# A change to a kernel

A Trainium2 kernel in raw Bass. Each change is traced through the code before it is run; then its result is given, and at the end why.

## The inputs

From the reference program:

~~~python
kernel_name = 'mk_xattn_seq_d4_seqx_r4_9c9aa0'
~~~

The reference program's inputs, by name, type and shape:

~~~text
x: float32 [8, 100, 512]
ctx_2048: float32 [8, 361, 512]
mask_BxS2_ik0: int32 [8, 361]
mask_Bx1xSxS2_ff0: float32 [8, 1, 100, 361]
L0_xattn_q_w: float32 [512, 512]
L0_xattn_q_b: float32 [512]
L0_xattn_kv_w: float32 [512, 1024]
L0_xattn_kv_b: float32 [1024]
L0_xattn_out_w: float32 [512, 512]
L0_xattn_out_b: float32 [512]
L0_xattn_postnorm_w: float32 [512]
L0_xattn_mlp_w1: float32 [512, 2048]
L0_xattn_mlp_b1: float32 [2048]
L0_xattn_mlp_w2: float32 [2048, 512]
L0_xattn_mlp_b2: float32 [512]
L1_xattn_ln1_w: float32 [512]
L1_xattn_ln1_b: float32 [512]
L1_xattn_ln2_w: float32 [512]
L1_xattn_ln2_b: float32 [512]
L1_xattn_maa_x: float32 [512]
L1_xattn_maa_w: float32 [512]
L1_xattn_maa_k: float32 [512]
L1_xattn_maa_v: float32 [512]
L1_xattn_maa_r: float32 [512]
L1_xattn_maa_g: float32 [512]
L1_xattn_maa_w1: float32 [512, 160]
L1_xattn_maa_w2: float32 [5, 32, 512]
L1_xattn_time_decay: float32 [512]
L1_xattn_decay_w1: float32 [512, 64]
L1_xattn_decay_w2: float32 [64, 512]
L1_xattn_faaaa: float32 [32, 16, 1]
L1_xattn_Wr: float32 [512, 512]
L1_xattn_Wk: float32 [512, 512]
L1_xattn_Wv: float32 [512, 512]
L1_xattn_Wg: float32 [512, 512]
L1_xattn_Wo: float32 [512, 512]
L1_xattn_gn_w: float32 [512]
L1_xattn_gn_b: float32 [512]
L1_xattn_fmaa_k: float32 [512]
L1_xattn_fmaa_r: float32 [512]
L1_xattn_fWk: float32 [512, 512]
L1_xattn_fWr: float32 [512, 512]
L1_xattn_fWv: float32 [512, 512]
L2_xattn_ln1_scale: float32 [512]
L2_xattn_ln1_offset: float32 [512]
L2_xattn_wq1: float32 [512, 2048]
L2_xattn_bq1: float32 [2048]
L2_xattn_wk1: float32 [512, 2048]
L2_xattn_bk1: float32 [2048]
L2_xattn_wv1: float32 [512, 2048]
L2_xattn_bv1: float32 [2048]
L2_xattn_wo1: float32 [2048, 512]
L2_xattn_bo1: float32 [512]
L2_xattn_bias_k1: float32 [1, 1, 16, 128]
L2_xattn_bias_v1: float32 [1, 1, 16, 128]
L2_xattn_ln2_scale: float32 [512]
L2_xattn_ln2_offset: float32 [512]
L2_xattn_wq2: float32 [512, 2048]
L2_xattn_bq2: float32 [2048]
L2_xattn_wk2: float32 [512, 2048]
L2_xattn_bk2: float32 [2048]
L2_xattn_wv2: float32 [512, 2048]
L2_xattn_bv2: float32 [2048]
L2_xattn_wo2: float32 [2048, 512]
L2_xattn_bo2: float32 [512]
L2_xattn_bias_k2: float32 [1, 1, 16, 128]
L2_xattn_bias_v2: float32 [1, 1, 16, 128]
L2_xattn_ln_mlp_scale: float32 [512]
L2_xattn_ln_mlp_offset: float32 [512]
L2_xattn_w_fc1: float32 [512, 2048]
L2_xattn_b_fc1: float32 [2048]
L2_xattn_w_fc2: float32 [2048, 512]
L2_xattn_b_fc2: float32 [512]
L3_xattn_Wq: float32 [512, 512]
L3_xattn_bq: float32 [512]
L3_xattn_Wk: float32 [512, 128]
L3_xattn_bk: float32 [128]
L3_xattn_Wv: float32 [512, 128]
L3_xattn_bv: float32 [128]
L3_xattn_Wo: float32 [512, 512]
L3_xattn_bo: float32 [512]
L3_xattn_gamma: float32 [512]
L3_xattn_beta: float32 [512]
~~~

## The kernel

This version passes the check below. Parts that the changes do not touch are left out, as marked.

~~~python
from contextlib import ExitStack
import concourse.bass as bass
from concourse import mybir
F32 = mybir.dt.float32
F32R = mybir.dt.float32r
I32 = mybir.dt.int32
ALU = mybir.AluOpType
ACT = mybir.ActivationFunctionType
AX = mybir.AxisListType
P = 128
B, L, D = 8, 100, 512
S = 361
# ... lines 13 to 145 left out
def layer0_attention(nc, k, ins, ctx, attT):
# ... lines 147 to 150 left out
    RING = 8
    TURN, ATTEND = 3, 4
# ... lines 153 to 171 left out
    BANKS = 2
# ... lines 173 to 175 left out
    with ExitStack() as own:
# ... lines 177 to 183 left out
        mask_add = [sb(f"mask_add{s}", [L, N0]) for s in range(2)]
# ... lines 185 to 193 left out
        probs = [sb(f"probs{i}", [L, N0]) for i in range(RING)]
# ... lines 195 to 198 left out
        work = [own.enter_context(nc.psum_tensor(f"work{i}", [P, 512], F32)) for i in range(BANKS)]
        ps_scores = [own.enter_context(nc.psum_tensor(f"scores{i}", [P, 512], F32)) for i in range(QUAD0)]
# ... lines 201 to 214 left out
        keys_done, keys_copied = sem("l0_keys_done"), sem("l0_keys_copied")
        values_done, values_copied = sem("l0_values_done"), sem("l0_values_copied")
# ... lines 217 to 220 left out
        shifted = sem("l0_shifted")
# ... lines 222 to 228 left out
        def bank(kind, b, j):
            return work[number[kind, b, j] % BANKS]
        def wait_evacuated(eng, kind, b, j):
# ... lines 232 to 235 left out
            elif kind == "k":
                eng.wait_ge(keys_copied, KT * b + j + 1)
            else:
                eng.wait_ge(values_copied, NT0 * b + j + 1)
# ... lines 240 to 279 left out
        def _(pool):
            k.sems.clear_ended(pool)
            pool.memset(hcat[:, 3, :], 0.0).then_inc(padded, 1)
            for h in range(HEADS):
                pool.wait_ge(inverted, h + 1)
                p, column_ = probs[h % RING], h % (2 * H0)
# ... lines 286 to 288 left out
        def _(pe):
# ... lines 290 to 324 left out
            def scores(b, m):
                s, h = b % 2, b * H0 + m * QUAD0
                pe.wait_ge(q_copied, b + 1)
                pe.wait_ge(keys_copied, KT * b + m + 1)
                for i in range(QUAD0):
                    if h + i >= QUAD0:
                        pe.wait_ge(shifted, h + i - QUAD0 + 1)
                    rows = slice(DH0 * i, DH0 * (i + 1))
                    pe.matmul(ps_scores[i][0:L, 0:N0], qT[s][rows, m, :], keysT[s][rows, m, :], start=True, stop=True
                              ).then_inc(scored, 1)
            def turn(h):
# ... lines 336 to 338 left out
                for j in range(NT0):
                    mm = pe.transpose(ps_probsT[0:T0, j * L:(j + 1) * L], probs[h % RING][:, j * T0:(j + 1) * T0],
                                      k.ident[0:L, 0:L])
                mm.then_inc(turned, 1)
            def attend(b, m):
                h = b * H0 + m * QUAD0
                if m == 0:
                    pe.wait_ge(values_copied, NT0 * (b + 1))
# ... lines 347 to 358 left out
            for g in range(HEADS + ATTEND):
# ... lines 360 to 364 left out
                if 0 <= g - TURN < HEADS:
                    turn(g - TURN)
                for u in units[1:]:
                    unit(*u)
                h = g - ATTEND
# ... lines 370 to 372 left out
        def _(act):
            def evacuate(kind, b, j):
# ... lines 375 to 382 left out
                elif kind == "k":
# ... lines 384 to 386 left out
                    act.activation(keysT[s][:, j, :], src[:, 0:N0], ACT.Identity, scale=1.0 / DH0,
                                   bias=keys_bias[:, j:j + 1]).then_inc(keys_copied, 1)
# ... lines 389 to 403 left out
            for g in range(HEADS + ATTEND):
                if g < HEADS:
                    act.wait_ge(shifted, g + 1)
                    column_ = g % (2 * H0)
                    act.activation(probs[g % RING][:], probs[g % RING][:], ACT.Exp, scale=-1.0,
                                   bias=neg_max[:, column_:column_ + 1], accum_out=sums[:, column_:column_ + 1]
                                   ).then_inc(exped, 1)
                h = g - TURN
# ... lines 412 to 416 left out
                h = g - ATTEND
# ... lines 418 to 423 left out
        def _(dve):
            def evacuate(kind, b, j):
# ... lines 426 to 436 left out
                elif kind == "v":
# ... lines 438 to 440 left out
                    dve.tensor_tensor(values[s][:, j, :], src[0:T0, :], v_bias[0:T0, 1:2 * D:2], ALU.add
                                      ).then_inc(values_copied, 1)
            def build_mask(b):
                dve.wait_ge(mask_loaded, 16 * (b + 1))
                if b >= 2:
                    dve.wait_ge(shifted, H0 * (b - 1))
                dve.tensor_scalar(mask_add[b % 2][:, 0:S], mask_i[:], 0, MASKED, ALU.is_equal, ALU.mult
# ... lines 448 to 461 left out
            for s in range(2):
                dve.memset(mask_add[s][:, S:S + L], 0.0)
                last = dve.memset(mask_add[s][:, S + L:N0], MASKED)
# ... lines 465 to 476 left out
            for g in range(HEADS + ATTEND):
                if g < HEADS:
# ... lines 479 to 484 left out
                    dve.tensor_tensor_reduce(probs[g % RING][:], ps_scores[g % QUAD0][0:L, 0:N0], mask_add[b % 2][:],
                                             -1.0, 3e38, ALU.add, ALU.min, neg_max[:, column_:column_ + 1]
                                             ).then_inc(shifted, 1)
                if 1 <= g <= HEADS:
                    invert(g - 1)
                h = g - TURN
# ... lines 491 to 514 left out
        before = self.first[stage] + j - len(self.banks)
# ... lines 516 to 529 left out
def psum_banks(nc, ctx, name, n):
    return [ctx.enter_context(nc.psum_tensor(f"{name}{i}", [P, 512], F32)) for i in range(n)]
# ... lines 532 to 564 left out
def statistics_semaphores(nc, k, ctx):
    k.stat_sem = {n: ctx.enter_context(nc.semaphore(f"norm_{n}")) for n in
                  ("summed", "aggregated", "shifted", "inverted", "normed")}
    k.norms = 0
def norm_half_dve(dve, k, src, dst, stats, eps, half, n):
# ... lines 570 to 581 left out
    dve.tensor_scalar(stats.shifted[:, r], stats.mean_var[:, r, 1], eps, None, ALU.add).then_inc(sem["shifted"], 1)
# ... lines 583 to 587 left out
def invert_half_pool(pool, k, stats, half, n):
    r = slice(4 * half, 4 * half + 4)
    pool.wait_ge(k.stat_sem["shifted"], n + 1)
    pool.tensor_tensor(stats.inverse[:, r], stats.shifted[:, r], k.minus_half[0:L, 0:4], ALU.pow
                       ).then_inc(k.stat_sem["inverted"], 1)
def norm_stats(nc, ctx, name):
    def sb(what, shape):
        return ctx.enter_context(nc.sbuf_tensor(f"{name}_{what}", shape, F32))
# ... lines 596 to 598 left out
    stats.shifted = sb("shifted", [L, B])
    stats.inverse = sb("inverse", [L, B])
    return stats
def norm_features(nc, k, ctx, name, dst, scale, offset, eps, split=None, state=None, add_row=None):
# ... lines 603 to 606 left out
    with ExitStack() as own:
# ... lines 608 to 610 left out
        tiles = Tiles(k, name, psum_banks(nc, own, f"{name}_ps", 8), [("T", 2 * KT, "ad")])
# ... lines 612 to 658 left out
def mlp(nc, k, ctx, name, hT, w1, w2, bias1, func):
# ... lines 660 to 668 left out
    with ExitStack() as own:
# ... lines 670 to 675 left out
        banks = psum_banks(nc, own, f"{name}_ps", UP)
        sums = psum_banks(nc, own, f"{name}_sums", KT)
        ps_token = psum_banks(nc, own, f"{name}_token", 1)
# ... lines 679 to 837 left out
def layer0_output(nc, k, ins, ctx, attT, split):
    with ExitStack() as own:
# ... lines 840 to 851 left out
        tiles = Tiles(k, "l0o", psum_banks(nc, own, "l0o_ps", 8),
# ... lines 853 to 957 left out
def layer1_mixing(nc, k, ins, ctx, xa, T):
    with ExitStack() as own:
# ... lines 960 to 985 left out
        tiles = Tiles(k, "l1m", psum_banks(nc, own, "l1m_ps", 8), stages)
# ... lines 987 to 1255 left out
def layer1_output(nc, k, ins, ctx, T, yT):
    with ExitStack() as own:
# ... lines 1258 to 1267 left out
        tiles = Tiles(k, "l1o", psum_banks(nc, own, "l1o_ps", 8),
# ... lines 1269 to 1319 left out
                tiles.wait_out(pool, "own", [j])
# ... lines 1321 to 1334 left out
                tiles.wait_filled(dve, "own", j)
                dve.tensor_tensor(tile_of(square, j), tiles.bank("own", j)[:, 0:HALF], tile_of(T["v"], j), ALU.mult
                                  ).then_inc(tiles.emptied["d"], 1)
# ... lines 1338 to 1350 left out
def layer1_channel_mix(nc, k, ins, ctx, xc):
    with ExitStack() as own:
# ... lines 1353 to 1365 left out
        tiles = Tiles(k, "l1c", psum_banks(nc, own, "l1c_ps", 8),
# ... lines 1367 to 1471 left out
def layer2_attention(nc, k, ins, ctx, layer, hT):
    w = {n: ins[f"L2_xattn_{n}{layer}"] for n in WEIGHTS2}
    W = G2 * DH2
    with ExitStack() as own:
# ... lines 1476 to 1492 left out
        probs = [sb(f"p{i}", [L, N2]) for i in range(4)]
# ... lines 1494 to 1498 left out
        work = psum_banks(nc, own, f"work2_{layer}_", 3)
        ps_scores = psum_banks(nc, own, f"scores2_{layer}_", 2)
        ps_turned = psum_banks(nc, own, f"turned2_{layer}_", 2)
        ps_o = psum_banks(nc, own, f"o2_{layer}_", 1)[0]
# ... lines 1503 to 1535 left out
        assert TILES2 % len(work) == 0
        def bank(*tile):
            return work[ROUND_TILES.index(tile) % len(work)]
# ... lines 1539 to 1558 left out
        def _(pool):
# ... lines 1560 to 1563 left out
            for i in range(4):
                last = pool.memset(probs[i][:, N2 - 1:N2], 0.0)
# ... lines 1566 to 1580 left out
        def _(pe):
# ... lines 1582 to 1584 left out
            with pe.Fori(0, N_GROUPS) as group:
                with pe.Fori(0, HALVES) as half:
                    r = HALVES * group + half
                    def start_tile(*tile):
                        wait_copied(pe, r, ROUND_TILES.index(tile) - len(work))
# ... lines 1590 to 1592 left out
                    def keys(c, j):
# ... lines 1594 to 1612 left out
                    def scores(x):
# ... lines 1614 to 1620 left out
                        pe.matmul(ps_scores[x % 2][0:L, 0:KEYS2], qT[:, j, c * L:(c + 1) * L], keysT[c % 2][:, j, :],
                                  start=True, stop=True).then_inc(scored, 1)
                    def turn(x):
                        pe.wait_ge(scaled, at(r, UNITS, x))
                        pe.wait_ge(turned_copied, at(r, UNITS, x - 2))
                        for n in range(NT2):
                            mm = pe.transpose(ps_turned[x % 2][0:T2, n * L:(n + 1) * L],
                                              probs[x % 4][:, n * T2:(n + 1) * T2], k.ident[0:L, 0:L])
# ... lines 1629 to 1659 left out
                    for j in range(G2):
                        keys(0, j)
                        if j < NT2:
                            value_tile(0, j)
                    for x in range(UNITS + 1):
# ... lines 1665 to 1667 left out
                        if c + 1 < QUAD:
                            keys(c + 1, j)
# ... lines 1670 to 1679 left out
        def _(act):
# ... lines 1681 to 1687 left out
            with act.Fori(0, N_GROUPS) as group:
# ... lines 1689 to 1697 left out
                with act.Fori(0, HALVES) as half:
# ... lines 1699 to 1711 left out
                    for x in range(UNITS + 1):
                        c, j = unit_of(x)
                        if x < UNITS:
                            act.wait_ge(maxed, at(r, UNITS, x))
                            act.wait_ge(turned, at(r, UNITS, x - 4))
                            act.activation(probs[x % 4][:, 0:KEYS2], ps_scores[x % 2][0:L, 0:KEYS2], ACT.Exp,
# ... lines 1718 to 1727 left out
        def _(dve):
# ... lines 1729 to 1735 left out
            with dve.Fori(0, N_GROUPS) as group:
# ... lines 1737 to 1741 left out
                with dve.Fori(0, HALVES) as half:
# ... lines 1743 to 1762 left out
                    for x in range(UNITS + 1):
                        c, j = unit_of(x)
                        if x < UNITS:
                            dve.wait_ge(scored, at(r, UNITS, x))
                            dve.tensor_reduce(neg_max[:, x:x + 1], ps_scores[x % 2][0:L, 0:KEYS2], AX.X, ALU.max,
# ... lines 1768 to 1771 left out
                            p = probs[x % 4][:, 0:KEYS2]
# ... lines 1773 to 1784 left out
            hT = Split(own, nc, f"l2_hT{layer}", [P, KT, B * L])
            with ExitStack() as inner:
                whole = inner.enter_context(nc.sbuf_tensor(f"l2_whole{layer}", [P, KT, B * L], F32))
                norm_features(nc, k, ctx, f"l2ln{layer}", whole,
                              f"L2_xattn_ln{layer}_scale", f"L2_xattn_ln{layer}_offset", 1e-5, split=hT,
                              add_row=ins[f"L2_xattn_bo{layer}"])
            layer2_attention(nc, k, ins, ctx, layer, hT)
    with ExitStack() as own:
        hT = Split(own, nc, "l2_hTm", [P, KT, B * L])
        with ExitStack() as inner:
            whole = inner.enter_context(nc.sbuf_tensor("l2_whole_m", [P, KT, B * L], F32))
            norm_features(nc, k, ctx, "l2lnm", whole, "L2_xattn_ln_mlp_scale", "L2_xattn_ln_mlp_offset", 1e-5,
                          split=hT, add_row=ins["L2_xattn_b_fc2"])
        mlp(nc, k, ctx, "l2mlp", hT, ins["L2_xattn_w_fc1"], ins["L2_xattn_w_fc2"], "L2_xattn_b_fc1", ACT.Gelu)
H3, KV3, Q3, DH3 = 32, 8, 4, 16
T3, NT3 = 121, 3
N3 = T3 * NT3
def layer3_queries(nc, k, ins, ctx, queries):
    with ExitStack() as own:
        own.callback(k.sems.end_phase)
        Wq = own.enter_context(nc.sbuf_tensor("Wq3", [P, KT, D], F32))
        Wq_grouped = own.enter_context(nc.sbuf_tensor("Wq3_grouped", [P, KT, Q3, P], F32))
        xT = own.enter_context(nc.sbuf_tensor("xT3", [P, KT, B * L], F32))
        whole = own.enter_context(nc.sbuf_tensor("queries_whole", [P, Q3, B * L], F32))
        tiles = Tiles(k, "l3q", psum_banks(nc, own, "l3q_ps", 8),
                      [("xT", 2 * KT, "ad"), ("q", HALVES * Q3, "da")])
        loaded = k.sems.take("l3q_loaded")
        grouped = k.sems.take("l3q_grouped")
        rounded = k.sems.take("l3q_rounded")
        block = own.enter_context(nc.Block())
        @block.sync
        def _(sp):
            load_features(sp, Wq, ins["L3_xattn_Wq"], loaded)
        @block.gpsimd
        def _(pool):
            k.sems.clear_ended(pool)
        @block.tensor
        def _(pe):
            turn_tokens(pe, k, tiles, "xT", k.X, lambda b: None)
            pe.wait_ge(grouped, KT)
            for half in range(HALVES):
                tiles.wait_out(pe, "xT", range(half * KT, (half + 1) * KT))
                for g in range(Q3):
                    j = half * Q3 + g
                    tiles.wait_free(pe, "q", j)
                    for t in range(KT):
                        mm = pe.matmul(tiles.bank("q", j)[:, 0:HALF], Wq_grouped[:, t, g, :], half_tokens(xT, t, half),
                                       start=(t == 0), stop=(t == KT - 1))
                    mm.then_inc(tiles.filled, 1)
        @block.scalar
        def _(act):
            for j in tiles.mine("a", "xT"):
                tiles.wait_filled(act, "xT", j)
                act.activation(half_tokens(xT, j % KT, j // KT), tiles.bank("xT", j)[:, 0:HALF], ACT.Copy
                               ).then_inc(tiles.emptied["a"], 1)
            for j in tiles.mine("a", "q"):
                tiles.wait_filled(act, "q", j)
                act.activation(half_tokens(whole, j % Q3, j // Q3), tiles.bank("q", j)[:, 0:HALF], ACT.Identity,
                               bias=column(k, "L3_xattn_bq", j % Q3)).then_inc(tiles.emptied["a"], 1)
            round_tiles(act, tiles, "q", queries, whole, rounded)
        @block.vector
        def _(dve):
            for j in tiles.mine("d", "xT"):
                tiles.wait_filled(dve, "xT", j)
                dve.tensor_copy(half_tokens(xT, j % KT, j // KT), tiles.bank("xT", j)[:, 0:HALF]
                                ).then_inc(tiles.emptied["d"], 1)
            dve.wait_ge(loaded, 16)
            for t in range(KT):
                dve.tensor_copy(Wq_grouped[:, t].rearrange("p g (v d) -> p g v d", v=KV3),
                                Wq[:, t, :].rearrange("p (v g d) -> p g v d", v=KV3, g=Q3)).then_inc(grouped, 1)
            for j in tiles.mine("d", "q"):
                tiles.wait_filled(dve, "q", j)
                dve.tensor_scalar(half_tokens(whole, j % Q3, j // Q3), tiles.bank("q", j)[:, 0:HALF],
                                  column(k, "L3_xattn_bq", j % Q3), None, ALU.add).then_inc(tiles.emptied["d"], 1)
            split_tiles(dve, queries, whole, rounded)
def layer3_attention(nc, k, ins, ctx, queries, attT):
    BLOCKS = 3
    PAIRS = KV3 // 2
    R = 2 * DH3
    EVEN = N3 + N3 % 2
# ... lines 1865 to 1876 stand in the diff
        e, x = divmod(x, GROUP)
        m, g = divmod(x, Q3)
        return b, e, m, g
    with ExitStack() as own:
        own.callback(k.sems.end_phase)
        def sb(name, shape, dt=F32):
            return own.enter_context(nc.sbuf_tensor(name, shape, dt))
        def sem(name):
            return k.sems.take(name)
        Wk = sb("Wk3", [P, KT, P])
        Wv = sb("Wv3", [P, KT, P])
        v_bias = sb("v_bias3", [P, P])
        head_rows = sb("head_rows", [P, KV3])
        ones = sb("ones3", [T3, 2, R])
        cT = [sb(f"cT3_{s}", [P, KT, N3]) for s in range(2)]
        cT_parts = [sb(f"cT3_{part}", [P, KT, S]) for part in ("hi", "lo")]
        mask_add = [sb(f"mask3_{s}", [L, N3]) for s in range(2)]
        q_heads = [sb(f"q_heads3_{s}", [BLOCKS * R, KV3, Q3, L], F32R) for s in range(2)]
        q_batch = [sb(f"q_batch3_{s}", [P, 2, Q3, L]) for s in range(2)]
        keysT = sb("keysT3", [P, N3])
        keys_hi = sb("keys_hi3", [P, N3], F32R)
        keys = [sb(f"keys3_{s}", [BLOCKS * R, PAIRS, EVEN], F32R) for s in range(2)]
        values = [sb(f"values3_{s}", [T3, NT3, PAIRS, 2, R]) for s in range(2)]
        probs = [sb(f"probs3_{i}", [L, N3]) for i in range(PROBS)]
# ... lines 1901 to 1908 stand in the diff
        padded = sem("padded3")
        rows_ready = sem("head_rows_ready")
        cT_loaded = sem("cT3_loaded")
        cT_summed = sem("cT3_summed")
        mask_loaded = [sem(f"mask3_loaded{s}") for s in range(2)]
        keys_done, values_done = sem("keys_done3"), sem("values_done3")
        keys_copied = sem("keys_copied3")
        keys_rounded = sem("keys_rounded3")
        hi_stacked = sem("hi_stacked3")
        lo_stacked = sem("lo_stacked3")
        values_copied = sem("values_copied3")
        q_loaded = sem("q_loaded3")
        headed = sem("headed3")
        scored = sem("scored3")
        shifted = sem("shifted3")
        exped = sem("exped3")
        turned = sem("turned3")
        copied_act, copied_dve = sem("copied_act3"), sem("copied_dve3")
        attended = sem("attended3")
        inverted = sem("inverted3")
        att_copied = sem("att_copied3")
        def wait_probsT(eng, h):
            eng.wait_ge(copied_act, h // 2 + 1)
            if h:
                eng.wait_ge(copied_dve, (h + 1) // 2)
        def probsT_of(h):
            b, e, m, g = head_of(h)
            return probsT[h // GROUP % 2][m][:, :, g * L:(g + 1) * L]
        block = own.enter_context(nc.Block())
        @block.sync
        def _(sp):
            load_features(sp, Wk, ins["L3_xattn_Wk"], loaded)
            load_features(sp, Wv, ins["L3_xattn_Wv"], loaded)
            sp.dma_start(v_bias[:], ins["L3_xattn_bv"].partition_broadcast(P)).then_inc(loaded, 16)
            sp.wait_ge(padded, 1)
            for b in range(B):
                s = b % 2
                if b >= 2:
                    sp.wait_ge(headed, BLOCKS * PAIRS * (b - 1))
                for n, part in enumerate((queries.hi, queries.lo)):
                    sp.dma_start(q_batch[s][:, n], part[:, :, b * L:(b + 1) * L].bitcast(F32)).then_inc(q_loaded, 16)
                if b:
                    sp.wait_ge(cT_summed, b)
                for dst, part in zip(cT_parts, ("hi", "lo")):
                    sp.dma_start(dst[:], k.ctxT[part][b].bitcast(F32)).then_inc(cT_loaded, 16)
                if b >= 2:
                    sp.wait_ge(shifted, H3 * (b - 1))
                sp.dma_start(mask_add[s][:, 0:S], ins["mask_Bx1xSxS2_ff0"][b, 0]).then_inc(mask_loaded[s], 16)
        @block.gpsimd
        def _(pool):
            k.sems.clear_ended(pool)
            for s in range(2):
                pool.memset(values[s][:], 0.0)
                pool.memset(cT[s][:, :, S:N3], 0.0)
                pool.memset(keys[s][:, :, N3:EVEN].bitcast(F32), 0.0)
                pool.memset(mask_add[s][:, S:N3], MASKED)
            pool.memset(ones[:, 0, 0:DH3], 1.0)
            pool.memset(ones[:, 0, DH3:R], 0.0)
            pool.memset(ones[:, 1, 0:DH3], 0.0)
            pool.memset(ones[:, 1, DH3:R], 1.0).then_inc(padded, 1)
            pool.wait_ge(rows_ready, 1)
            for b in range(B):
                s = b % 2
                pool.wait_ge(cT_loaded, 32 * (b + 1))
                if b >= 2:
                    pool.wait_ge(values_done, b - 1)
                if b:
                    pool.wait_ge(headed, BLOCKS * PAIRS * b)
                pool.tensor_tensor(cT[s][:, :, 0:S], cT_parts[0][:], cT_parts[1][:], ALU.add).then_inc(cT_summed, 1)
                pool.wait_ge(cT_summed, b + 1)
                if b >= 2:
                    pool.wait_ge(scored, H3 * (b - 1))
                pool.wait_ge(q_loaded, 32 * (b + 1))
                for m in range(PAIRS):
                    rows = slice(R * m, R * (m + 1))
                    for block_, part in enumerate((0, 0, 1)):
                        n = BLOCKS * PAIRS * b + BLOCKS * m + block_
                        if n:
                            pool.wait_ge(headed, n)
                        pool.tensor_tensor(
                            q_heads[s][R * block_:R * (block_ + 1), 2 * m:2 * m + 2],
                            q_batch[s][rows, part].unsqueeze(1).broadcast_to([R, 2, Q3, L]),
                            head_rows[rows, 2 * m:2 * m + 2].unsqueeze(2).unsqueeze(3).broadcast_to([R, 2, Q3, L]),
                            ALU.mult).then_inc(headed, 1)
        @block.tensor
        def _(pe):
            pe.wait_ge(loaded, 48)
            def project_keys(b, t):
# ... lines 1997 to 2010 stand in the diff
                if piece == PIECES - 1:
                    mm.then_inc(values_done, 1)
            def scores(h):
                b, e, m, g = head_of(h)
                if g == 0 and e == 0:
# ... lines 2016 to 2024 stand in the diff
                if h >= 2:
                    wait_probsT(pe, h - 2)
                for j in range(NT3):
                    mm = pe.transpose(ps_turned[h % 2][0:T3, j * L:(j + 1) * L],
                                      probs[h % PROBS][:, j * T3:(j + 1) * T3], k.ident[0:L, 0:L])
                mm.then_inc(turned, 1)
            def attend(b, e, piece):
                j, part = divmod(piece, 2)
                group = 2 * b + e
                if piece == 0:
                    wait_probsT(pe, GROUP * group + GROUP - 1)
                    if e == 0:
                        pe.wait_ge(values_copied, b + 1)
                        if b:
                            pe.wait_ge(att_copied, Q3 * b)
                for m in range(PAIRS):
                    if part == 0:
                        pe.matmul(ps_att[R * m:R * (m + 1), 0:Q3 * L], values[b % 2][:, j, m, e, :],
                                  probsT[group % 2][m][:, j, :], start=(e == 0 and j == 0), stop=(e == 1 and j == NT3 - 1))
                    else:
                        mm = pe.matmul(ps_sums[R * m:R * (m + 1), 0:Q3 * L], ones[:, e, :], probsT[group % 2][m][:, j, :],
                                       start=(e == 0 and j == 0), stop=(e == 1 and j == NT3 - 1))
                if piece == PIECES - 1:
                    mm.then_inc(attended, 1)
            for t in range(KT):
                project_keys(0, t)
            for piece in range(PIECES):
                project_values(0, piece)
            for h in range(HEADS + ATTEND[1][-1] + 1 - H3):
                if h < HEADS:
                    scores(h)
                if 0 <= h - TURN < HEADS:
                    turn(h - TURN)
                b, x = divmod(h, H3)
                if b and x + H3 in ATTEND[1]:
                    attend(b - 1, 1, ATTEND[1].index(x + H3))
                if b < B and x in ATTEND[0]:
                    attend(b, 0, ATTEND[0].index(x))
                if b + 1 < B:
                    if 0 <= x - KEYS < KT:
                        project_keys(b + 1, x - KEYS)
                    if x in VALUES:
                        project_values(b + 1, VALUES.index(x))
        @block.scalar
        def _(act):
            def copy_keys(b):
                act.wait_ge(keys_done, b + 1)
                if b:
                    act.wait_ge(lo_stacked, PAIRS * b)
                act.activation(keysT[:], work[0][:, 0:N3], ACT.Identity, bias=column(k, "L3_xattn_bk")
                               ).then_inc(keys_copied, 1)
            def round_keys(b):
                act.wait_ge(keys_copied, b + 1)
                act.activation(keys_hi[:], keysT[:], ACT.Copy).then_inc(keys_rounded, 1)
            def stack_pair(b, m, copy):
                if copy == 0:
                    act.wait_ge(keys_rounded, b + 1)
                rows = slice(2 * R * copy, 2 * R * copy + R)
                act.activation(keys[b % 2][rows, m, 0:N3], keysT[R * m:R * (m + 1), :], ACT.Copy).then_inc(hi_stacked, 1)
            copy_keys(0)
            round_keys(0)
            for m in range(PAIRS):
                for copy in range(2):
                    stack_pair(0, m, copy)
            for h in range(HEADS + TURN):
                if h < HEADS:
                    act.wait_ge(shifted, h + 1)
                    act.activation(probs[h % PROBS][:], probs[h % PROBS][:], ACT.Exp, bias=neg_max[:, h % H3:h % H3 + 1],
                                   scale=-1.0).then_inc(exped, 1)
                x = h - TURN
                if x >= 0 and x % 2 == 0:
                    act.wait_ge(turned, x + 1)
                    if x >= 2 * GROUP:
                        act.wait_ge(attended, x // GROUP - 1)
                    act.activation(probsT_of(x), ps_turned[x % 2][0:T3, 0:NT3 * L].rearrange("p (j l) -> p j l", j=NT3),
                                   ACT.Copy).then_inc(copied_act, 1)
                b, x = divmod(h, H3)
                if b + 1 < B:
                    if x == KEYS_COPY:
                        copy_keys(b + 1)
                    if x == KEYS_COPY + 1:
                        round_keys(b + 1)
                    if x in STACK:
                        stack_pair(b + 1, *divmod(STACK.index(x), 2))
        @block.vector
        def _(dve):
            dve.tensor_scalar(head_rows[:], k.head_of[:], DH3 ** -0.5, None, ALU.mult).then_inc(rows_ready, 1)
            dve.wait_ge(loaded, 48)
            dve.wait_ge(padded, 1)
            def copy_values(b, e):
                if e == 0:
                    dve.wait_ge(values_done, b + 1)
                    if b >= 2:
                        dve.wait_ge(attended, 2 * (b - 1))
                src = work[1][0:T3, 0:NT3 * P].rearrange("p (j m e d) -> p j m e d", j=NT3, m=PAIRS, e=2)
                bias = v_bias[0:T3, :].rearrange("p (m e d) -> p m e d", m=PAIRS, e=2)
                for j in range(NT3):
                    last = dve.tensor_tensor(values[b % 2][:, j, :, e, e * DH3:(e + 1) * DH3], src[:, j, :, e, :],
                                             bias[:, :, e, :], ALU.add)
                if e == 1:
                    last.then_inc(values_copied, 1)
            def stack_pair(b, m):
                dve.wait_ge(keys_rounded, b + 1)
                rows = slice(R * m, R * (m + 1))
                dve.tensor_tensor(keys[b % 2][R:2 * R, m, 0:N3], keysT[rows, :], keys_hi[rows, :].bitcast(F32), ALU.subtract
                                  ).then_inc(lo_stacked, 1)
            def copy_attended(b, g):
                if g == 0:
                    dve.wait_ge(attended, 2 * (b + 1))
                columns = slice(g * L, (g + 1) * L)
                dve.reciprocal(inverse[:, columns], ps_sums[:, columns]).then_inc(inverted, 1)
                dve.wait_ge(inverted, Q3 * b + g + 1)
                dve.tensor_tensor(attT[:, g, b * L:(b + 1) * L], ps_att[:, columns], inverse[:, columns], ALU.mult
                                  ).then_inc(att_copied, 1)
            for e in range(2):
                copy_values(0, e)
            for m in range(PAIRS):
                stack_pair(0, m)
            for h in range(HEADS + DIVIDE + 2 * Q3):
                b, x = divmod(h, H3)
                if h < HEADS:
                    if x == 0:
                        dve.wait_ge(mask_loaded[b % 2], 16 * (b // 2 + 1))
# ... lines 2148 to 2154 stand in the diff
                    dve.wait_ge(turned, y + 1)
                    if y >= 2 * GROUP:
                        dve.wait_ge(attended, y // GROUP - 1)
                    dve.tensor_copy(probsT_of(y), ps_turned[y % 2][0:T3, 0:NT3 * L].rearrange("p (j l) -> p j l", j=NT3)
                                    ).then_inc(copied_dve, 1)
                if b and x - DIVIDE in range(0, 2 * Q3, 2):
                    copy_attended(b - 1, (x - DIVIDE) // 2)
                if b + 1 < B:
                    if x - KEYS_COPY - 5 in range(0, 2 * PAIRS, 2):
                        stack_pair(b + 1, (x - KEYS_COPY - 5) // 2)
                    if x in (VALUES[-1] + 1, VALUES[-1] + 3):
                        copy_values(b + 1, (x - VALUES[-1]) // 2)
def layer3_output(nc, k, ins, ctx, attT, out):
    with ExitStack() as own:
        own.callback(k.sems.end_phase)
        def sb(name, shape):
            return own.enter_context(nc.sbuf_tensor(name, shape, F32))
        def sem(name):
            return k.sems.take(name)
        Wo = sb("Wo3", [P, KT, D])
        rows = {n: sb(f"{n}_row3", [L, D]) for n in ("bo", "gamma", "beta")}
        Y = sb("Y3", [L, B, D])
        stats = norm_stats(nc, own, "l3n")
        n0 = k.norms
        k.norms += HALVES
        tiles = Tiles(k, "l3o", psum_banks(nc, own, "l3o_ps", 8), [("out", B, "d")])
        loaded = sem("l3o_loaded")
        LOADS = 2 * Q3 + len(rows)
        residual = sem("l3o_residual")
        scaled = sem("l3o_scaled")
        offset = sem("l3o_offset")
        stored = sem("l3o_stored")
        block = own.enter_context(nc.Block())
        @block.sync
        def _(sp):
            rows_of = ins["L3_xattn_Wo"].rearrange("(m e g d) n -> m e d g n", m=KT, e=2, g=Q3)
            for m in range(KT):
                for e in range(2):
                    first = (2 * m + e) * DH3
                    sp.dma_start(Wo[first:first + DH3, :, :], rows_of[m, e]).then_inc(loaded, 16)
            for n, row in rows.items():
                sp.dma_start(row[:], ins[f"L3_xattn_{n}"].partition_broadcast(L)).then_inc(loaded, 16)
            for b in range(B):
                sp.wait_ge(offset, b + 1)
                sp.dma_start(out[b], Y[:, b, :]).then_inc(stored, 16)
            sp.wait_ge(stored, 16 * B)
        @block.tensor
        def _(pe):
            pe.wait_ge(loaded, LOADS * 16)
            project_tokens(pe, tiles, "out", attT, Wo, KT)
        @block.gpsimd
        def _(pool):
            k.sems.clear_ended(pool)
            pool.wait_ge(loaded, LOADS * 16)
            for b in range(B):
                pool.tensor_tensor(Y[:, b, :], k.X[:, b, :], rows["bo"][:], ALU.add).then_inc(residual, 1)
            for half in range(HALVES):
                invert_half_pool(pool, k, stats, half, n0 + half)
                for c in range(4):
                    b = 4 * half + c
                    pool.wait_ge(scaled, b + 1)
                    pool.tensor_tensor(Y[:, b, :], Y[:, b, :], rows["beta"][:], ALU.add).then_inc(offset, 1)
        @block.vector
        def _(dve):
            for half in range(HALVES):
                for c in range(4):
                    b = 4 * half + c
                    tiles.wait_filled(dve, "out", b)
                    dve.wait_ge(residual, b + 1)
                    dve.tensor_tensor(Y[:, b, :], Y[:, b, :], tiles.bank("out", b)[0:L, :], ALU.add
                                      ).then_inc(tiles.emptied["d"], 1)
                tiles.wait_out(dve, "out", [4 * half + 3])
                norm_half_dve(dve, k, Y, Y, stats, 1e-6, half, n0 + half)
                for c in range(4):
                    b = 4 * half + c
                    dve.wait_ge(k.stat_sem["normed"], 4 * n0 + b + 1)
                    dve.tensor_tensor(Y[:, b, :], Y[:, b, :], rows["gamma"][:], ALU.mult).then_inc(scaled, 1)
def layer3(nc, k, ins, ctx, out):
    with ExitStack() as own:
        attT = own.enter_context(nc.sbuf_tensor("attT3", [P, KT, B * L], F32))
# ... lines 2235 to 2271 left out
~~~

## The check

Each version is built for the chip and then run in the instruction-level simulator with its race detector on. The run must end, and the outputs must be finite and agree with the reference within bounds. A version can fail by a data race, a semaphore race, a deadlock, NaN or inf, wrong values, a read of memory that it has not written, or a refusal by the build. The simulator fills memory that was never written with NaN and refuses most reads of bytes that still belong to an earlier tile. The race detector takes semaphore waits and drains, with what follows from them, as order. Queue order serves between TensorE's matmuls and transposes, except in the row-tile case below; on another engine it does not order a compute instruction's write after an earlier compute instruction's read, whatever the distance. It also counts as data races, when nothing orders them, two engines on one PSUM bank and 32-partition quadrant, reads included; two matmuls from different row tiles of one tiling mode into one bank and quadrant; and two Pool instructions in which different Q7 cores both read or both write the same 16 partitions, the cores being counted from each operand's start partition. A wait on an engine's compute instruction covers its earlier compute instructions. Most reads of SBUF or PSUM bytes last written under another tensor's name are refused, padding included.

## Change 1, to the kernel above

~~~diff
--- before.py
+++ after.py
@@ -1865,12 +1865,13 @@
     PROBS = 8
     GROUP = PAIRS * Q3
     HEADS = B * H3
-    TURN = 3
+    TURN = 4
+    SCORES = 3
     PIECES = 2 * NT3
-    ATTEND = ([GROUP + 5 + 2 * i for i in range(PIECES)], [2 * GROUP + 4 + i for i in range(PIECES)])
-    KEYS, VALUES = 10, (14, 16, 18, 22, 24, 26)
+    ATTEND = ([GROUP + 6 + 2 * i for i in range(PIECES)], [2 * GROUP + 5 + i for i in range(PIECES)])
+    KEYS, VALUES = 10, (17, 18, 19, 20, 24, 26)
     KEYS_COPY = KEYS + KT + 1
-    DIVIDE = 11
+    DIVIDE = 12
     STACK = [KEYS_COPY + 2 + i for i in range(0, 14, 2)] + [H3 - 1]
     def head_of(h):
         b, x = divmod(h, H3)
@@ -1901,8 +1902,8 @@
         probsT = [[sb(f"probsT3_{i}_{m}", [T3, NT3, Q3 * L]) for m in range(PAIRS)] for i in range(2)]
         neg_max = sb("neg_max3", [L, H3])
         inverse = sb("inverse3", [P, Q3 * L])
-        work = psum_banks(nc, own, "work3_", 2)
-        ps_scores = psum_banks(nc, own, "scores3_", 2)
+        work = psum_banks(nc, own, "work3_", 1) * 2
+        ps_scores = psum_banks(nc, own, "scores3_", SCORES)
         ps_turned = psum_banks(nc, own, "turned3_", 2)
         ps_att, ps_sums = psum_banks(nc, own, "att3_", 2)
         loaded = sem("loaded3")
@@ -1997,14 +1998,14 @@
                 if t == 0:
                     pe.wait_ge(cT_summed, b + 1)
                     if b:
-                        pe.wait_ge(keys_copied, b)
+                        pe.wait_ge(values_copied, b)
                 mm = pe.matmul(work[0][:, 0:N3], Wk[:, t, :], cT[b % 2][:, t, :], start=(t == 0), stop=(t == KT - 1))
                 if t == KT - 1:
                     mm.then_inc(keys_done, 1)
             def project_values(b, piece):
                 j, half = divmod(piece, 2)
-                if piece == 0 and b:
-                    pe.wait_ge(values_copied, b)
+                if piece == 0:
+                    pe.wait_ge(keys_copied, b + 1)
                 for t in range(KT // 2 * half, KT // 2 * (half + 1)):
                     mm = pe.matmul(work[1][0:T3, j * P:(j + 1) * P], cT[b % 2][:, t, j * T3:(j + 1) * T3], Wv[:, t, :],
                                    start=(t == 0), stop=(t == KT - 1))
@@ -2016,9 +2017,9 @@
                     pe.wait_ge(hi_stacked, 2 * (PAIRS * b + m + 1))
                     pe.wait_ge(lo_stacked, PAIRS * b + m + 1)
                     pe.wait_ge(headed, BLOCKS * (PAIRS * b + m + 1))
-                if h >= 2:
-                    pe.wait_ge(shifted, h - 1)
-                pe.matmul(ps_scores[h % 2][0:L, 0:EVEN], q_heads[b % 2][:, 2 * m + e, g, :], keys[b % 2][:, m, :],
+                if h >= SCORES:
+                    pe.wait_ge(shifted, h - SCORES + 1)
+                pe.matmul(ps_scores[h % SCORES][0:L, 0:EVEN], q_heads[b % 2][:, 2 * m + e, g, :], keys[b % 2][:, m, :],
                           start=True, stop=True).then_inc(scored, 1)
             def turn(h):
                 pe.wait_ge(exped, h + 1)
@@ -2148,7 +2149,7 @@
                     dve.wait_ge(scored, h + 1)
                     if h >= PROBS:
                         dve.wait_ge(turned, h - PROBS + 1)
-                    dve.tensor_tensor_reduce(probs[h % PROBS][:], ps_scores[h % 2][0:L, 0:N3], mask_add[b % 2][:],
+                    dve.tensor_tensor_reduce(probs[h % PROBS][:], ps_scores[h % SCORES][0:L, 0:N3], mask_add[b % 2][:],
                                              -1.0, 3e38, ALU.add, ALU.min, neg_max[:, x:x + 1]).then_inc(shifted, 1)
                 y = h - TURN
                 if 0 <= y < HEADS and y % 2 == 1:
~~~

### Trace

1. The diff, hunk by hunk.
 - Constants: `TURN` 3→4, new `SCORES = 3`, `ATTEND` shifted by one in both lists, `VALUES` moved, `DIVIDE` 11→12. These place turns, attends, value projections and divisions in the head loops.
 - PSUM: `work` becomes one bank listed twice; `ps_scores` takes three banks.
 - `project_keys`: the wait on `keys_copied, b` becomes `values_copied, b`.
 - `project_values`: the wait on `values_copied, b` becomes `keys_copied, b + 1`, now for b = 0 too.
 - `scores`: ring index `h % SCORES`, wait `shifted >= h - SCORES + 1`.
 - DVE reduce: reads `ps_scores[h % SCORES]`.

2. Constants in numbers. L = 100, S = 361, N3 = 121·3 = 363, EVEN = 364, Q3 = 4, PAIRS = 8//2 = 4, GROUP = 16, H3 = 32, HEADS = 256, PIECES = 6, PROBS = 8. KT is 512/128 = 4. KEYS_COPY = 10 + 4 + 1 = 15. `ATTEND[0]` is 16 + 6 + 2i for i = 0..5, which is 22, 24, 26, 28, 30, 32. `ATTEND[1]` is 32 + 5 + i, which is 37..42. `STACK` is 17, 19, …, 29, 31.

3. PSUM space. work 1, scores 3, turned 2, att and sums 2: eight banks. The Trainium skill gives eight 2 KiB banks per partition, so the set fits exactly. A score row of 364 fp32 is 1456 bytes, and a values region of 3·128 fp32 is 1536 bytes; both stay in one bank.

4. Does the single work bank let keys and values overwrite each other? For batch b, keys write `work[0][:, 0:N3]` after `pe.wait_ge(values_copied, b)`. That counts one per batch, raised on the last e = 1 copy, and a wait on it covers the earlier e = 0 copies on DVE. Values piece 0 waits `keys_copied >= b + 1`, raised by ACT's read of `work[0]`. Pieces 1 to 5 follow on PE. The removed `values_copied` wait in `project_values` is carried by the keys wait earlier in PE order. The next writer always waits for the last reader, so no two engines share this bank at once.

5. Accumulation in that bank. Each values piece pair runs t = 0..1 then 2..3 on its own columns, `start` at t = 0, and the pair for j ends before j + 1 starts. Keys for a batch end at x = 13, values begin at x = 17. No two groups are open together there, so a cleared has_written bit harms nothing.

6. Does the prologue block? PE issues keys(0), raising `keys_done` to 1, then waits for `keys_copied >= 1`. ACT opens with `copy_keys(0)`, which needs only `keys_done >= 1`. In the loop, values(b+1, 0) at x = 17 needs ACT's `copy_keys(b + 1)` at x = 15. ACT's iteration 15 needs exp of that head, whose score PE issued two iterations earlier, and `lo_stacked >= 4·b`, raised in an earlier batch. It opens.

7. Scores ring. At h = 3 the wait is `shifted >= 1`, so head 0 has left bank 0; at h = 100, `shifted >= 98`, head 97, and 97 % 3 = 100 % 3 = 1. The reader uses the same index. Sound.

8. Probs ring with TURN = 4. DVE at h waits `turned >= h - 7`, head h − 8. PE turns that head in iteration h − 4, whose scores need `shifted >= h - 6`, meaning head h − 7. DVE has passed that by then. No cycle here.

9. Which attend pieces are actually issued? The loop takes `b, x = divmod(h, H3)`, so x lies in 0..31. The e = 0 branch is `if b < B and x in ATTEND[0]`. Entries 22, 24, 26, 28 and 30 are met; 32 is not. Before the change the last entry was 16 + 5 + 10 = 31, which was met. So `attend(b, 0, 5)` is never called for any batch. The e = 1 branch tests `x + H3 in ATTEND[1]`, met at x = 5..10, so all six of its pieces run.

10. What is lost with that piece? Piece 5 carries `if piece == PIECES - 1: mm.then_inc(attended, 1)`, and the sums matmul for j = 2, e = 0. `attended` therefore rises only from e = 1: once per batch, first at h = 32 + 10 = 42.

11. Who waits on `attended` before that? ACT copies head y when h − 4 = y is even: `if x >= 2 * GROUP: act.wait_ge(attended, x // GROUP - 1)`. For head 32, in ACT iteration 36, that is `attended >= 1`. DVE's copy of head 33, in iteration 37, waits for the same value. Under the intended schedule group 0 would have supplied it.

12. Can PE reach h = 42 to supply it? At h = 36 PE turns head 32, needing head 30 copied; ACT did that in iteration 34, without an attended wait as 30 < 32. At h = 37 PE turns head 33, needing head 31, copied by DVE in iteration 35. `attend(0, 1, 0)` then needs `wait_probsT(pe, 31)`, that is `copied_act >= 16` and `copied_dve >= 16`: both reached.
 At h = 38 PE runs `scores(38)`, needing `shifted >= 36`: reached. Then `turn(34)` calls `wait_probsT(pe, 32)`, needing `copied_act >= 17`. The seventeenth copy is head 32, where ACT stands waiting for `attended >= 1`. PE's increment lies at h = 42, behind this wait.

13. Could anything else raise `attended`? The only increment printed is the one in `attend`, on PE. PE waits for ACT, ACT waits for PE. DVE joins them at head 33. No schedule avoids it, as each wait is met in program order.

14. Remaining places. `copy_attended` starts at x = 12 and waits `attended >= 2 * (b + 1)`; with one increment per batch it too would be short, but the run stops earlier. The loop bound 256 + 42 + 1 − 32 = 267 covers the last e = 1 piece (h = 266). The new DVE and PE operands keep their engines and memories, all PSUM tensors of 128 partitions.

15. Ranking. The work-bank sharing and the score ring close on their waits. The missing e = 0 piece would also leave the softmax sums short, but values are never delivered: the cycle at PE h = 38, ACT iteration 36 in batch 1 of layer 3 is certain. The forecast is that the run never ends, with PE, ACT and DVE waiting on each other.

Verdict before the run: it deadlocks (chance of passing: 2 in 100).

### Result

The version deadlocked.

~~~text
DeadlockException: Deadlock detected!
simulate(): machine quiescent with 9 timeline(s) still parked — deadlock:
  Core 0: PE waits for ACT, ACT waits for PE.
  The program has branches, so an instruction said to be still to come may never run.
  Core 0: PE is stuck at I-15776 (EventSemaphore, just before kernel.py:2029): copied_act3 (Sem184) is 16 and must be >= 17. ACT I-18245 (Activation, kernel.py:2100) would add 1, but ACT is stuck at it; 111 more instructions would add to it.
  Core 0: ACT is stuck at I-18245 (Activation, kernel.py:2100): attended3 (Sem186) is 0 and must be >= 1. PE I-15834 (Matmult, kernel.py:2046) would add 1, but comes 45 instructions after I-15776, where PE is stuck; 7 more instructions would add to it.
  Core 0: DVE is stuck at I-19296 (TensorCopy, kernel.py:2159): attended3 (Sem186) is 0 and must be >= 1. PE I-15834 (Matmult, kernel.py:2046) would add 1, but comes 45 instructions after I-15776, where PE is stuck; 7 more instructions would add to it.
  Core 0: SP is stuck at I-15117 (DMACopy, kernel.py:1957): shifted3 (Sem181) is 38 and must be >= 64. DVE I-20992 (ISA, kernel.py:2152) would add 1, but comes 3 instructions after I-19296, where DVE is stuck; 217 more instructions would add to it.
  Core 0: PL is stuck at I-15265 (EventSemaphore, just before kernel.py:1989): scored3 (Sem18
~~~

## Trying a fix

Steps 9 to 12 found it: `ATTEND[0]` ends at 32, `x` at 31. `attended3` stays 0, so ACT and DVE stop at 1; PE stops with `copied_act3` at 16, needing 17. Starting `ATTEND[0]` at `GROUP + 5` restores slot 31. The message is cut at PL's `scored3`.

~~~diff
--- before.py
+++ after.py
@@ -1869,5 +1869,5 @@
     SCORES = 3
     PIECES = 2 * NT3
-    ATTEND = ([GROUP + 6 + 2 * i for i in range(PIECES)], [2 * GROUP + 5 + i for i in range(PIECES)])
+    ATTEND = ([GROUP + 5 + 2 * i for i in range(PIECES)], [2 * GROUP + 5 + i for i in range(PIECES)])
     KEYS, VALUES = 10, (17, 18, 19, 20, 24, 26)
     KEYS_COPY = KEYS + KT + 1
~~~

The e = 0 pieces run at x = 21 to 31, so `attended` rises before head 32 is copied in iteration 36. At x = 21, `turn(17)` has already waited for head 15's copy, and DVE finishes `copy_attended` at x = 18, so the earlier start adds no cycle. `VALUES` ends at 26 and `STACK` at 31, both inside the loop. The remaining risk is a race in later batches on the shared work bank, but its waits alternate completely. A pass is likely. Chance of passing: 93 in 100.

The patched version passed the check.

The patch cures the fault: the run confirms that all six e = 0 pieces now fit the head loop and that later batches also finish. It gives up the shift of the e = 0 list, and keeps the e = 1 shift and the rest of the change. The printed `VALUES` and `STACK` need no mending. No hunk was tested alone, and the patched version was not run on a chip.

## Why change 1 failed

The rule comes from the code: a wait is met only by increments that can be reached while that wait is still closed, and a piece whose slot lies outside the range of the value tested for it (`x` for e = 0, `x + H3` for e = 1) is never issued, its increment with it. Before the change the last slot, 16 + 5 + 10 = 31, was just inside. A chip would hang too, since these are the program's own waits; the Trainium skill's hang guide names unsatisfiable semaphore waits as a cause.

The trace in hindsight. The forecast was right, and by the true cause. Step 9 decided it, by testing 32 against x in 0..31, and the counts of steps 11 and 12 hold. One phrase is false: step 15's "PE, ACT and DVE waiting on each other". The cycle is PE and ACT; DVE waits for PE, but PE is stuck on `copied_act`, and of DVE the call `wait_probsT(pe, 32)` needs only `copied_dve >= 16`, which is already met. One count is false too: step 6 gives `lo_stacked >= 4·b` for `copy_keys(b + 1)`, whose wait is 4·(b + 1). Those increments still come from an earlier batch's iterations or from the prologue, so the step's conclusion holds. The short softmax sums have the same missing piece as their source, and no run shows them by themselves. The patched version's pass agrees, in the simulator, with what steps 4 to 8 conclude on the shared work bank and the rings, whose lines it keeps.

To carry over. When a hand-built schedule list is shifted, check every entry against the range of the loop variable that is tested for membership, and list the semaphore increments carried by any entry that falls outside it.
